# A change to a kernel

A Trainium2 kernel in raw Bass for eight cores. Each change is traced through the code before it is run; then its result is given, and at the end why.

## The inputs

From the reference program:

~~~python
kernel_name = 'mk_recurrent_d1_jaxref_4096_8bd208'
def setup_inputs(seed: int = 0):
    np.random.seed(seed)
    _w = jnp.asarray
    def _L0_attn_setup():
        import jax, jax.numpy as jnp
        import numpy as np
        D_MODEL = 4096
        NUM_HEADS = 32
        HEAD_DIM = D_MODEL // NUM_HEADS
        Q_LAT = 12
        KV_LAT = 4
        B, S = (2, 2048)
        key = jax.random.key(seed)
        ks = jax.random.split(key, 6)
        sc = lambda fan_in: 1.0 / np.sqrt(fan_in)
        return {'x': jax.random.normal(ks[0], (B, S, D_MODEL), jnp.float32), 'Wq_d': jax.random.normal(ks[1], (D_MODEL, Q_LAT), jnp.float32) * sc(D_MODEL), 'bq_d': jnp.zeros((Q_LAT,), jnp.float32), 'W_qk': jax.random.normal(ks[2], (Q_LAT, NUM_HEADS * KV_LAT), jnp.float32) * sc(Q_LAT), 'b_qk': jnp.zeros((NUM_HEADS * KV_LAT,), jnp.float32), 'Wkv_d': jax.random.normal(ks[3], (D_MODEL, KV_LAT), jnp.float32) * sc(D_MODEL), 'bkv_d': jnp.zeros((KV_LAT,), jnp.float32), 'Wv_u': jax.random.normal(ks[4], (KV_LAT, NUM_HEADS * HEAD_DIM), jnp.float32) * sc(KV_LAT), 'bv_u': jnp.zeros((NUM_HEADS * HEAD_DIM,), jnp.float32), 'Wo': jax.random.normal(ks[5], (NUM_HEADS * HEAD_DIM, D_MODEL), jnp.float32) * sc(NUM_HEADS * HEAD_DIM), 'bo': jnp.zeros((D_MODEL,), jnp.float32)}
    _L0_attn_in = _L0_attn_setup()
    def _L0_ffn_setup():
        import jax, jax.numpy as jnp
        import numpy as np
        N_EXPERTS = 28
        TOP_K = 2
        RANK = 8
        LORA_ALPHA = 16
        SCALING = LORA_ALPHA / RANK
        TEMP = 1.0
        key = jax.random.key(seed)
        ks = jax.random.split(key, 5)
        B, S, D_IN, D_OUT = (4, 2048, 4096, 4096)
        x = jax.random.normal(ks[0], (B, S, D_IN), dtype=jnp.float32)
        base_W = jax.random.normal(ks[1], (D_OUT, D_IN), dtype=jnp.float32) * (1.0 / np.sqrt(D_IN))
        gate_W = jax.random.normal(ks[2], (N_EXPERTS, D_IN), dtype=jnp.float32) * (1.0 / np.sqrt(D_IN))
        lora_A = jax.random.normal(ks[3], (N_EXPERTS, RANK, D_IN), dtype=jnp.float32) * (1.0 / np.sqrt(D_IN))
        lora_B = jax.random.normal(ks[4], (N_EXPERTS, D_OUT, RANK), dtype=jnp.float32) * 0.01
        return {'x': x, 'base_W': base_W, 'gate_W': gate_W, 'lora_A': lora_A, 'lora_B': lora_B}
    _L0_ffn_in = _L0_ffn_setup()
    _d = {
        "L0_attn_x": _L0_attn_in["x"],
        "L0_attn_Wq_d": _L0_attn_in["Wq_d"],
        "L0_attn_bq_d": _L0_attn_in["bq_d"],
        "L0_attn_W_qk": _L0_attn_in["W_qk"],
        "L0_attn_b_qk": _L0_attn_in["b_qk"],
        "L0_attn_Wkv_d": _L0_attn_in["Wkv_d"],
        "L0_attn_bkv_d": _L0_attn_in["bkv_d"],
        "L0_attn_Wv_u": _L0_attn_in["Wv_u"],
        "L0_attn_bv_u": _L0_attn_in["bv_u"],
        "L0_attn_Wo": _L0_attn_in["Wo"],
        "L0_attn_bo": _L0_attn_in["bo"],
        "L0_ffn_base_W": _L0_ffn_in["base_W"],
        "L0_ffn_gate_W": _L0_ffn_in["gate_W"],
        "L0_ffn_lora_A": _L0_ffn_in["lora_A"],
        "L0_ffn_lora_B": _L0_ffn_in["lora_B"],
    }
    _x0 = _d["L0_attn_x"]
    _d["L0_attn_x"] = jax.random.normal(jax.random.fold_in(jax.random.key(seed), 1), (4, 2048, 4096), dtype=_x0.dtype)
    del _x0
    return _d
~~~

## The kernel

This version passes the check below.

~~~python
import math
from contextlib import ExitStack
import numpy as np
import concourse.bass as bass
import concourse.mybir as mybir
from concourse.bass_utils import run_bass_kernel_spmd
F32 = mybir.dt.float32
BF16 = mybir.dt.bfloat16
F16 = mybir.dt.float16
AF = mybir.ActivationFunctionType
ALU = mybir.AluOpType
AX = mybir.AxisListType
FULL_CFG = dict(D=4096, T=1024, H=32, DH=128, QL=12, KL=4, E=28, R=8)
def build(cfg):
    D, T, H, DH = cfg["D"], cfg["T"], cfg["H"], cfg["DH"]
    QL, KL, E, R = cfg["QL"], cfg["KL"], cfg["E"], cfg["R"]
    KT = D // 128
    NT = T // 128
    ER = E * R
    N1 = 128
    N2 = ER - N1
    CH = 512
    EPS = 1e-5
    NLA = ER + E
    NKI = KT + 2
    XR, SQR = 12, 4
    PR = 5
    F1S = 26
    STEPS = 256
    UA, UT = 4, 52
    def step(u):
        return u // 128, (u // 64) % 2, (u // 16) % 4, u % 16
    ffn_at = [[] for _ in range(STEPS)]
    for g in range(STEPS // 16):
        for i, (s0, n) in enumerate(((0, 5), (5, 5), (10, 6))):
            lo = 0
            for k in range(n):
                hi = -(-NKI * (k + 1) // n)
                ffn_at[16 * g + s0 + k].append((UA + 3 * g + i, lo, hi))
                lo = hi
    unit_end = {blk[-1][0]: u for u, blk in enumerate(ffn_at)}
    extra_at = [[] for _ in range(STEPS)]
    ends = sorted(unit_end.values())
    extra_at[6].append(("k", 0, 0))
    m_step = ends[2:2 + KT]
    for m in range(KT):
        extra_at[m_step[m]].append(("m", m, 0))
    for ph in range(3):
        extra_at[64 * (ph + 1) + 3].append(("d", ph, 0))
    for n in range(13):
        at = max(133 + 7 * n, unit_end.get(4 * n + 2, 0) + 3)
        extra_at[min(u for u in ends if u >= at and u not in (193, 194, 195))].append(("f", n, 0))
    tail = [(UT + i, []) for i in range(2 * KT - UT)]
    tail[0][1].extend([("d", 3, 0), ("f", 0, 1)])
    for i, fs in ((1, ((1, 1), (2, 1))), (2, ((3, 1), (4, 1))), (3, ((5, 1), (6, 1))), (4, ((7, 1), (8, 1))),
                  (5, ((9, 1), (10, 1))), (6, ((11, 1), (12, 1))), (7, ((13, 0), (13, 1))), (8, ((14, 0),)),
                  (9, ((14, 1),)), (10, ((15, 0),)), (11, ((15, 1),))):
        tail[i][1].extend([("f", n, c) for n, c in fs])
    order = []
    for u in range(STEPS):
        order += [("s", u, 0), ("s", u, 1)] + extra_at[u]
    for _, ex in tail:
        order += ex
    pair = {e: i for i, e in enumerate(order)}
    finals = [e for e in order if e[0] == "f"]
    fin_no = {e: i for i, e in enumerate(finals)}
    NB = sum(e[0] == "f" for u in range(STEPS) for e in extra_at[u])
    def xbuf(i):
        return (i % 2, i // 2) if i < NB else (2 + (i - NB) % 5, (i - NB) // 5)
    nc = bass.Bass("TRN2", target_bir_lowering=False)
    dx = nc.dram_tensor("xT_own", [128, KT * T], F32, kind="ExternalInput")
    dxo = nc.dram_tensor("xT_oth", [128, KT * T], F32, kind="ExternalInput")
    dlatc = nc.dram_tensor("latc", [128, KT * 16], F32, kind="ExternalInput")
    dla = nc.dram_tensor("la", [128, KT * NLA], F32, kind="ExternalInput")
    dwqk = nc.dram_tensor("wqkz", [32, 8 * 128], F32, kind="ExternalInput")
    dwvu = nc.dram_tensor("wvuz", [128, H * 32], F32, kind="ExternalInput")
    dbias = nc.dram_tensor("biasv", [128, 1], F32, kind="ExternalInput")
    dbqk = nc.dram_tensor("bqkv", [128, 8], F32, kind="ExternalInput")
    dbo = nc.dram_tensor("bo", [128, KT], F32, kind="ExternalInput")
    dsel2 = nc.dram_tensor("sel2", [128, 128], F32, kind="ExternalInput")
    dsel8 = nc.dram_tensor("sel8", [32, 8], F32, kind="ExternalInput")
    did = nc.dram_tensor("idm", [128, 128], F32, kind="ExternalInput")
    dwo = nc.dram_tensor("wol", [KT, 128, 16 * 256], F32, kind="ExternalInput")
    dbw = nc.dram_tensor("bwl", [KT, 128, NKI * 128], F32, kind="ExternalInput")
    dout = nc.dram_tensor("outT", [KT, 128, T], F32, kind="ExternalOutput")
    es = ExitStack()
    with es:
        sbw = lambda st_, name, shape, dt: st_.enter_context(nc.sbuf_tensor(name, shape, dt))
        sbuf = lambda name, shape, dt: sbw(es, name, shape, dt)
        xb = sbuf("xb", [128, KT * T], BF16)
        bwr = sbuf("bwr", [128, 2 * NKI * 128], BF16)
        q1 = sbuf("q1", [128, 8 * CH], BF16)
        ckv4 = sbuf("ckv4", [128, 2 * T], BF16)
        kaug = sbuf("kaug", [128, 16 * 56], BF16)
        rstd = sbuf("rstd", [128, T], F32)
        hg1 = sbuf("hg1", [128, T], BF16)
        hg2 = sbuf("hg2", [128, T], BF16)
        wvuz = sbuf("wvuz_b", [128, H * 32], BF16)
        id_f = sbuf("id_f", [128, 128], F32)
        id_b = sbuf("id_b", [128, 128], BF16)
        sel2 = sbuf("sel2_f", [128, 128], F32)
        sel8 = sbuf("sel8_b", [32, 8], BF16)
        onesd = sbuf("onesd", [128, 128], BF16)
        ones8 = sbuf("ones8", [128, 8], BF16)
        biasv = sbuf("biasv_f", [128, 1], F32)
        ncs = sbuf("ncs", [128, 1], F32)
        bqk = sbuf("bqk_f", [128, 8], F32)
        bqkh = sbuf("bqkh", [128, 8], F32)
        bo_f = sbuf("bo_f", [128, KT], F32)
        boh = sbuf("boh", [128, KT], F32)
        f0a = sbuf("f0a", [128, 2 * CH], F16)
        f1a = sbuf("f1a", [128, 2 * CH], F16)
        es_q = ExitStack()
        q0 = sbw(es_q, "q0", [128, 8 * CH], BF16)
        es_q.close()
        es_xr = ExitStack()
        xr = [sbw(es_xr, "xr%d" % i, [128, 2 * CH], F32) for i in range(2)]
        es1 = ExitStack()
        latw = sbw(es1, "latw", [128, KT * 128], BF16)
        xsq = sbw(es1, "xsq", [128, SQR * T], BF16)
        la = sbw(es1, "la_b", [128, KT * NLA], BF16)
        xst = sbw(es1, "xst", [128, XR * T], BF16)
        mean_f = sbw(es1, "mean_f", [128, T], F32)
        var_f = sbw(es1, "var_f", [128, T], F32)
        lat_f = sbw(es1, "lat_f", [128, T], F32)
        h1_f = sbw(es1, "h1_f", [128, T], F32)
        h2_f = sbw(es1, "h2_f", [128, T], F32)
        latc = sbw(es1, "latc_b", [128, KT * 16], BF16)
        wqkz = sbw(es1, "wqkz_b", [32, 8 * 128], BF16)
        lt_f = sbw(es1, "lt_f", [128, NT * E], F32)
        mk1 = sbw(es1, "mk1", [128, NT * E], F32)
        mk2 = sbw(es1, "mk2", [128, NT * E], F32)
        msk = sbw(es1, "msk", [128, NT * E], F32)
        gtk = sbw(es1, "gtk", [128, NT * E], F32)
        gtx = sbw(es1, "gtx", [128, NT * ER], BF16)
        mrow = sbw(es1, "mrow", [128, 6 * NT], F32)
        es1.close()
        es_tail = ExitStack()
        xr += [sbw(es_tail, "xr%d" % i, [128, 2 * CH], F32) for i in range(2, 6)]
        tbuf2 = sbw(es_tail, "tbuf2", [128, 2 * CH], F32)
        xr += [sbw(es_tail, "xr6", [128, 2 * CH], F32)]
        es_tail.close()
        es2 = ExitStack()
        wor = sbw(es2, "wor", [128, 2 * 16 * 256], BF16)
        pbuf = sbw(es2, "pbuf", [128, PR * 2 * CH], BF16)
        abuf = sbw(es2, "abuf", [128, 2 * T], BF16)
        f0b = sbw(es2, "f0b", [128, 14 * CH], F16)
        f1b = sbw(es2, "f1b", [128, (F1S - 2) * CH], F16)
        mbuf = sbw(es2, "mbuf", [128, 2 * D], BF16)
        tbuf = sbw(es2, "tbuf", [128, 2 * CH], F32)
        es2.close()
        es_xr.close()
        arena = es.enter_context(nc.psum_tensor("arena", [128, 8 * CH], F32))
        sem = lambda name: es.enter_context(nc.semaphore(name))
        d_small, d_latc, d_la, d_cst = sem("d_small"), sem("d_latc"), sem("d_la"), sem("d_cst")
        d_x = [sem("d_x%d" % i) for i in range(8)]
        d_xo = [sem("d_xo%d" % i) for i in range(XR)]
        d_bw = [sem("d_bw0"), sem("d_bw1")]
        d_wo = [sem("d_wo0"), sem("d_wo1")]
        d_xr = [sem("d_xr%d" % i) for i in range(7)]
        d_out = [sem("d_out%d" % i) for i in range(7)]
        p_cs, p_mean, p_st, p_lora, p_tr = sem("p_cs"), sem("p_mean"), sem("p_st"), sem("p_lora"), sem("p_tr")
        p_sto, p_q, p_gx, p_ka, p_ffn = sem("p_sto"), sem("p_q"), sem("p_gx"), sem("p_ka"), sem("p_ffn")
        p_sc, p_av, p_m, p_d, p_f = sem("p_sc"), sem("p_av"), sem("p_m"), sem("p_d"), sem("p_f")
        a_sq, a_sqo, a_mean, a_msq, a_ln = sem("a_sq"), sem("a_sqo"), sem("a_mean"), sem("a_msq"), sem("a_ln")
        a_rstd, a_h, a_gexp, a_q, a_exp = sem("a_rstd"), sem("a_h"), sem("a_gexp"), sem("a_q"), sem("a_exp")
        a_th = sem("a_th")
        v_one, v_latw, v_cst, v_lat, v_var = sem("v_one"), sem("v_latw"), sem("v_cst"), sem("v_lat"), sem("v_var")
        v_cen, v_ck, v_lg, v_top, v_gdel = sem("v_cen"), sem("v_ck"), sem("v_lg"), sem("v_top"), sem("v_gdel")
        v_gtx, v_hg, v_ka, v_f, v_cko = sem("v_gtx"), sem("v_hg"), sem("v_ka"), sem("v_f"), sem("v_cko")
        v_lato, v_m, v_nd, v_rec, v_a = sem("v_lato"), sem("v_m"), sem("v_nd"), sem("v_rec"), sem("v_a")
        v_w, v_u, v_o = sem("v_w"), sem("v_u"), sem("v_o")
        def bank(k, n=1):
            return arena[:, k * CH:(k + n) * CH]
        def tok(c):
            return slice(c * CH, (c + 1) * CH)
        def ktile(buf, kt, n):
            return buf[:, kt * n:(kt + 1) * n]
        def fslot(mo, c, n=1):
            s = mo % (F1S if c else 16)
            lo, hi = (f1a, f1b) if c else (f0a, f0b)
            return lo[:, s * CH:(s + n) * CH] if s < 2 else hi[:, (s - 2) * CH:(s - 2 + n) * CH]
        def pslot(u, half):
            e = (2 * u + half) % PR
            return pbuf[:, e * 2 * CH:(e + 1) * 2 * CH]
        def qslot(c, hf, i2):
            return (q1 if c else q0)[:, (hf * 4 + i2) * CH:(hf * 4 + i2 + 1) * CH]
        def mslot(m):
            return mbuf[:, (m % 2) * D + (m // 2) * 256:(m % 2) * D + (m // 2 + 1) * 256]
        def tb(i):
            return tbuf if i < NB or (i - NB) % 2 == 0 else tbuf2
        def tb_last(i):
            return None if i == 0 or i == NB + 1 else i - 1 if i <= NB else i - 2
        def x_load(g, kt):
            g.dma_start(out=ktile(xb, kt, T), in_=dx.ap()[:, kt * T:(kt + 1) * T]).then_inc(d_x[kt % 8], 16)
        def bw_load(g, mo):
            g.dma_start(out=ktile(bwr, mo % 2, NKI * 128), in_=dbw.ap()[mo]).then_inc(d_bw[mo % 2], 16)
        def wo_load(g, m):
            g.dma_start(out=ktile(wor, m % 2, 16 * 256), in_=dwo.ap()[m]).then_inc(d_wo[m % 2], 16)
        def prog_gpsimd(g):
            g.dma_start(out=latc[:, :], in_=dlatc.ap()).then_inc(d_latc, 16)
            for kt in range(KT):
                if kt >= 8:
                    g.wait_ge(d_x[kt % 8], 16 * (kt // 8))
                x_load(g, kt)
            for i in range(4):
                w = KT // 4 * NLA
                g.dma_start(out=la[:, i * w:(i + 1) * w], in_=dla.ap()[:, i * w:(i + 1) * w]).then_inc(d_la, 16)
            g.dma_start(out=wqkz[:, :], in_=dwqk.ap()).then_inc(d_cst, 16)
            g.dma_start(out=id_b[:, :], in_=did.ap()).then_inc(d_cst, 16)
            g.dma_start(out=sel8[:, :], in_=dsel8.ap()).then_inc(d_cst, 16)
            bw_load(g, 0)
            bw_load(g, 1)
            for kt in range(KT):
                if kt >= XR:
                    g.wait_ge(p_sto, kt - XR + 1)
                g.dma_start(out=ktile(xst, kt % XR, T), in_=dxo.ap()[:, kt * T:(kt + 1) * T]
                            ).then_inc(d_xo[kt % XR], 16)
            g.dma_start(out=wvuz[:, :], in_=dwvu.ap()).then_inc(d_cst, 16)
            g.wait_ge(p_ffn, 2)
            bw_load(g, 2)
            g.wait_ge(p_sto, KT)
            g.wait_ge(v_cko, 4)
            g.wait_ge(v_ka, 1)
            wo_load(g, 0)
            wo_load(g, 1)
            used = [(-1, 0, 3)] + [(unit_end[2 * mo - 3], 0, mo) for mo in range(4, UT // 2)]
            used += [(m_step[m - 2], 1, m) for m in range(2, KT)]
            used += [(unit_end.get(2 * mo - 3, STEPS + mo), 0, mo) for mo in range(UT // 2, KT)]
            for _, what, n in sorted(used):
                if what == 0:
                    g.wait_ge(p_ffn, 2 * n - 2)
                    bw_load(g, n)
                else:
                    g.wait_ge(p_m, n - 1)
                    wo_load(g, n)
        def ffn_mm(t, unit, ki, k):
            mo, c = divmod(unit, 2)
            w = ktile(bwr, mo % 2, NKI * 128)[:, ki * 128:(ki + 1) * 128]
            if ki < KT:
                x = ktile(xb, ki, T)[:, tok(c)]
            elif ki == KT:
                x = hg1[:, tok(c)]
            else:
                w, x = w[0:N2], hg2[0:N2, tok(c)]
            return t.matmul(bank(k), w, x, start=(ki == 0), stop=(ki == NKI - 1), skip_group_check=True)
        def ffn_block(t, unit, lo, hi):
            mo = unit // 2
            if lo == 0:
                t.wait_ge(d_bw[mo % 2], 16 * (mo // 2 + 1))
                t.wait_ge(v_f, unit)
            for ki in range(lo, hi):
                mm = ffn_mm(t, unit, ki, 7)
            if hi == NKI:
                mm.then_inc(p_ffn, 1)
        def pair_free(t, e):
            i = pair[e]
            if i < 3:
                if i == 0:
                    t.wait_ge(a_q, 16)
                elif i == 1:
                    t.wait_ge(v_f, 3)
                else:
                    t.wait_ge(v_lato, 2)
                return
            kind, n, h = order[i - 3]
            if kind == "s":
                t.wait_ge(a_exp, 2 * n + h + 1)
            elif kind == "k":
                t.wait_ge(v_ka, 2)
            elif kind == "m":
                t.wait_ge(v_m, n + 1)
            elif kind == "d":
                t.wait_ge(v_rec, n + 1)
            else:
                t.wait_ge(v_u, 2 * fin_no[order[i - 3]] + 2)
        def pair_bank(e, b):
            return bank(2 * (pair[e] % 3) + b)
        def extra_mms(t, e):
            kind, n, c = e
            if kind == "k":
                t.wait_ge(v_cko, 4)
                pair_free(t, e)
                for kt in range(8):
                    mm = t.matmul(pair_bank(e, 0)[:, kt * 8:(kt + 1) * 8], ckv4[0:32, T + kt * 128:T + (kt + 1) * 128],
                                  sel8[:, :], start=True, stop=True, skip_group_check=True)
                mm.then_inc(p_ka, 1)
            elif kind == "m":
                t.wait_ge(d_wo[n % 2], 16 * (n // 2 + 1))
                if n == 0:
                    t.wait_ge(d_cst, 16 * 4)
                pair_free(t, e)
                for i2 in range(4):
                    for j in range(4):
                        h = (n % 2) * 16 + i2 * 4 + j
                        mm = t.matmul(pair_bank(e, 0)[32 * j:32 * j + 32, 0:256], wvuz[:, h * 32:(h + 1) * 32],
                                      ktile(wor, n % 2, 16 * 256)[:, (i2 * 4 + j) * 256:(i2 * 4 + j + 1) * 256],
                                      start=(i2 == 0), stop=(i2 == 3), skip_group_check=True)
                mm.then_inc(p_m, 1)
            elif kind == "d":
                t.wait_ge(v_nd, n + 1)
                pair_free(t, e)
                t.matmul(pair_bank(e, 0), sel2[:, :], tbuf[:, 0:CH], start=True, stop=True,
                         skip_group_check=True).then_inc(p_d, 1)
            else:
                t.wait_ge(v_a, 2 * c + 2)
                t.wait_ge(v_m, 2 * n + 2)
                pair_free(t, e)
                for b in range(2):
                    for hf in range(2):
                        mm = t.matmul(pair_bank(e, b), mbuf[:, hf * D + (2 * n + b) * 128:hf * D + (2 * n + b + 1) * 128],
                                      abuf[:, hf * T + c * CH:hf * T + (c + 1) * CH],
                                      start=(hf == 0), stop=(hf == 1), skip_group_check=True)
                mm.then_inc(p_f, 1)
        def scores(t, u):
            c, hf, i2, kt = step(u)
            if u == 0:
                t.wait_ge(v_ck, 2)
            if u == 8:
                t.wait_ge(v_cko, 4)
            for j in range(4):
                if j % 2 == 0:
                    pair_free(t, ("s", u, j // 2))
                mm = t.matmul(pair_bank(("s", u, j // 2), j % 2), ckv4[32 * j:32 * j + 6, kt * 128:(kt + 1) * 128],
                              qslot(c, hf, i2)[32 * j:32 * j + 6, :], start=True, stop=True, skip_group_check=True)
                if j % 2 == 1:
                    mm.then_inc(p_sc, 1)
        def av(t, u):
            c, hf, i2, kt = step(u)
            first, last = u % 64 == 0, u % 64 == 63
            if u == 0:
                t.wait_ge(v_ka, 1)
            if u == 8:
                t.wait_ge(v_ka, 2)
            if first and u > 0:
                t.wait_ge(v_nd, u // 64)
            t.wait_ge(a_exp, 2 * u + 2)
            for j in range(4):
                mm = t.matmul(bank(6)[32 * j:32 * j + 32, :], kaug[:, kt * 56 + 24 - 8 * i2:kt * 56 + 56 - 8 * i2],
                              pslot(u, j // 2)[:, (j % 2) * CH:(j % 2 + 1) * CH],
                              start=first, stop=last, skip_group_check=True)
            mm.then_inc(p_av, 1)
        def prog_tensor(t):
            t.wait_ge(v_one, 2)
            t.wait_ge(v_latw, 6)
            for kt in range(KT):
                mm = t.matmul(bank(6)[:, 0:8], ktile(latw, kt, 128), ones8[:, :],
                              start=(kt == 0), stop=(kt == KT - 1), skip_group_check=True)
            mm.then_inc(p_cs, 1)
            for kt in range(KT):
                t.wait_ge(d_x[kt % 8], 16 * (kt // 8 + 1))
                s0, s1 = kt == 0, kt == KT - 1
                for c in range(2):
                    mm = t.matmul(bank(c), onesd[:, :], ktile(xb, kt, T)[:, tok(c)], start=s0, stop=s1,
                                  skip_group_check=True)
                if s1:
                    mm.then_inc(p_mean, 1)
                for c in range(2):
                    t.matmul(bank(4 + c), ktile(latw, kt, 128), ktile(xb, kt, T)[:, tok(c)], start=s0, stop=s1,
                             skip_group_check=True)
                t.wait_ge(a_sq, kt + 1)
                for c in range(2):
                    mm = t.matmul(bank(2 + c), onesd[:, :], ktile(xsq, kt % SQR, T)[:, tok(c)], start=s0, stop=s1,
                                  skip_group_check=True)
                mm.then_inc(p_st, 1)
            t.wait_ge(d_la, 16 * 4)
            t.wait_ge(d_bw[0], 16)
            t.wait_ge(a_mean, 1)
            t.wait_ge(v_var, 1)
            for kt in range(KT):
                t.wait_ge(v_cen, kt + 1)
                w = ktile(la, kt, NLA)
                for c in range(2):
                    t.matmul(bank(2 + c), w[:, 0:N1], ktile(xb, kt, T)[:, tok(c)], start=(kt == 0), stop=(kt == KT - 1),
                             skip_group_check=True)
                for c in range(2):
                    mm = t.matmul(bank(c)[0:NLA - N1, :], w[:, N1:NLA], ktile(xb, kt, T)[:, tok(c)],
                                  start=(kt == 0), stop=(kt == KT - 1), skip_group_check=True)
                if kt == KT - 1:
                    mm.then_inc(p_lora, 1)
                ffn_mm(t, 0, kt, 7)
            units = [(1, ki, 2) for ki in range(KT)] + [(2, ki, 3) for ki in range(KT)]
            units_late = [(un, ki, k) for un, k in ((0, 7), (1, 2), (2, 3)) for ki in (KT, KT + 1)]
            units_late += [(3, ki, 7) for ki in range(NKI)]
            t.wait_ge(a_h, 1)
            done = 0
            for o in range(KT):
                if o < 18:
                    upto = -(-len(units) * (o + 1) // 18)
                    for un, ki, k in units[done:upto]:
                        if un == 2 and ki == 0:
                            t.wait_ge(d_bw[1], 16)
                        ffn_mm(t, un, ki, k)
                    done = upto
                else:
                    if o == 18:
                        t.wait_ge(v_hg, 4)
                        done = 0
                    upto = -(-len(units_late) * (o - 17) // 18)
                    for un, ki, k in units_late[done:upto]:
                        if un == 3 and ki == 0:
                            t.wait_ge(v_f, 1)
                        mm = ffn_mm(t, un, ki, k)
                        if ki == NKI - 1:
                            mm.then_inc(p_ffn, 1)
                    done = upto
                if o == 1:
                    t.wait_ge(v_lg, 1)
                    for tt in range(NT):
                        mm = t.transpose(bank(6)[:, tt * E:(tt + 1) * E], lat_f[0:E, tt * 128:(tt + 1) * 128],
                                         id_f[0:E, 0:E])
                    mm.then_inc(p_tr, 1)
                if o >= 2 and (o - 2) % 3 == 0 and o < 26:
                    n = (o - 2) // 3
                    if n == 0:
                        t.wait_ge(d_cst, 16 * 3)
                        t.wait_ge(v_ck, 2)
                        t.wait_ge(a_h, 2)
                        t.wait_ge(v_lg, 1)
                    else:
                        t.wait_ge(a_q, 2 * n)
                    for c in range(2):
                        mm = t.matmul(bank(c), wqkz[:, n * 128:(n + 1) * 128], ckv4[0:32, tok(c)], start=True, stop=True,
                                      skip_group_check=True)
                    mm.then_inc(p_q, 1)
                if o in (9, 11, 13, 15):
                    n = (o - 9) // 2
                    blk, c = divmod(n, 2)
                    if n == 0:
                        t.wait_ge(v_gtx, 1)
                    else:
                        t.wait_ge(v_hg, n)
                    w = (N1, N2)[blk]
                    for i in range(4):
                        tt = 4 * c + i
                        mm = t.matmul(bank(6)[0:w, i * 128:(i + 1) * 128],
                                      gtx[:, tt * ER + blk * N1:tt * ER + blk * N1 + w], id_b[:, :],
                                      start=True, stop=True, skip_group_check=True)
                    mm.then_inc(p_gx, 1)
                if o == 19:
                    for kt in range(8):
                        mm = t.matmul(bank(6)[:, kt * 8:(kt + 1) * 8], ckv4[0:32, kt * 128:(kt + 1) * 128], sel8[:, :],
                                      start=True, stop=True, skip_group_check=True)
                    mm.then_inc(p_ka, 1)
                if o == 0:
                    t.wait_ge(v_lat, 1)
                t.wait_ge(d_xo[o % XR], 16 * (o // XR + 1))
                t.wait_ge(a_sqo, o + 1)
                for c in range(2):
                    xo = ktile(xst, o % XR, T)[:, tok(c)]
                    s0, s1 = o == 0, o == KT - 1
                    t.matmul(bank(4 + c)[0:32, :], onesd[:, 0:32], xo, start=s0, stop=s1, skip_group_check=True)
                    t.matmul(bank(4 + c)[32:64, :], onesd[:, 0:32], ktile(xsq, o % SQR, T)[:, tok(c)], start=s0, stop=s1,
                             skip_group_check=True)
                    mm = t.matmul(bank(4 + c)[64:96, :], ktile(latw, o, 128)[:, 0:32], xo, start=s0, stop=s1,
                                  skip_group_check=True)
                mm.then_inc(p_sto, 1)
            for un, ki, k in units_late[done:]:
                mm = ffn_mm(t, un, ki, k)
            mm.then_inc(p_ffn, 1)
            for u in range(STEPS):
                for unit, lo, hi in ffn_at[u]:
                    ffn_block(t, unit, lo, hi)
                scores(t, u)
                if u >= 2:
                    av(t, u - 2)
                for e in extra_at[u]:
                    extra_mms(t, e)
            ffn_block(t, UT, 0, 10)
            av(t, STEPS - 2)
            ffn_block(t, UT, 10, 20)
            av(t, STEPS - 1)
            for unit, extras in tail:
                ffn_block(t, unit, 20 if unit == UT else 0, NKI)
                for e in extras:
                    extra_mms(t, e)
        def prog_scalar(s):
            for kt in range(KT):
                s.wait_ge(d_x[kt % 8], 16 * (kt // 8 + 1))
                if kt >= SQR:
                    s.wait_ge(p_st, kt - SQR + 1)
                s.activation(ktile(xsq, kt % SQR, T), ktile(xb, kt, T), AF.Square).then_inc(a_sq, 1)
            s.wait_ge(p_mean, 1)
            s.activation(mean_f[:, :], bank(0, 2), AF.Identity).then_inc(a_mean, 1)
            s.wait_ge(a_mean, 1)
            s.activation(var_f[:, :], mean_f[:, :], AF.Square).then_inc(a_msq, 1)
            s.wait_ge(v_var, 1)
            s.activation(var_f[:, :], var_f[:, :], AF.Ln).then_inc(a_ln, 1)
            s.wait_ge(a_ln, 1)
            s.activation(rstd[:, :], var_f[:, :], AF.Exp, scale=-0.5).then_inc(a_rstd, 1)
            def square_oth(o):
                s.wait_ge(d_xo[o % XR], 16 * (o // XR + 1))
                if o < SQR:
                    s.wait_ge(p_st, KT)
                else:
                    s.wait_ge(p_sto, o - SQR + 1)
                s.activation(ktile(xsq, o % SQR, T), ktile(xst, o % XR, T), AF.Square).then_inc(a_sqo, 1)
            for o in range(SQR):
                square_oth(o)
            s.wait_ge(p_lora, 1)
            s.activation(h1_f[:, :], bank(2, 2), AF.Identity).then_inc(a_h, 1)
            s.activation(h2_f[0:N2, :], bank(0, 2)[0:N2], AF.Identity).then_inc(a_h, 1)
            for o in range(SQR, KT):
                if o - SQR == 5:
                    s.wait_ge(v_gdel, 1)
                    s.activation(mrow[:, 5 * NT:6 * NT], mrow[:, 4 * NT:5 * NT], AF.Exp, scale=-1.0).then_inc(a_gexp, 1)
                if o - SQR >= 2 and (o - SQR - 2) % 3 == 0 and o - SQR < 26:
                    n = (o - SQR - 2) // 3
                    s.wait_ge(p_q, n + 1)
                    s.wait_ge(v_cst, 2)
                    for c in range(2):
                        s.activation(qslot(c, n // 4, n % 4), bank(c), AF.Identity, bias=bqkh[:, n:n + 1],
                                     scale=0.5).then_inc(a_q, 1)
                square_oth(o)
            s.wait_ge(p_sto, KT)
            s.wait_ge(p_tr, 1)
            s.activation(lat_f[0:32, :], bank(4, 2)[0:32], AF.Identity).then_inc(a_mean, 1)
            s.wait_ge(a_mean, 2)
            s.activation(var_f[0:32, :], lat_f[0:32, :], AF.Square).then_inc(a_msq, 1)
            s.wait_ge(v_var, 2)
            s.activation(var_f[0:32, :], var_f[0:32, :], AF.Ln).then_inc(a_ln, 1)
            s.wait_ge(a_ln, 2)
            s.activation(var_f[0:32, :], var_f[0:32, :], AF.Exp, scale=-0.5).then_inc(a_rstd, 1)
            def tanh(e):
                i = fin_no[e]
                _, n, c = e
                s.wait_ge(v_f, 2 * (2 * n + 1) + c + 1)
                if tb_last(i) is not None:
                    s.wait_ge(v_o, tb_last(i) + 1)
                s.activation(tb(i)[:, :], fslot(2 * n, c, 2), AF.Tanh, scale=0.5).then_inc(a_th, 1)
            s.wait_ge(p_lora, 1)
            for u in range(STEPS):
                for e in extra_at[u]:
                    if e[0] == "f":
                        if fin_no[e] == 0:
                            s.wait_ge(v_a, 2)
                        elif u >= 193:
                            s.wait_ge(v_a, 3)
                        tanh(e)
                for half in range(2):
                    k = 2 * u + half
                    s.wait_ge(p_sc, k + 1)
                    if k >= PR:
                        s.wait_ge(p_av, (k - PR) // 2 + 1)
                    p = 2 * (pair[("s", u, half)] % 3)
                    s.activation(pslot(u, half), bank(p, 2), AF.Exp).then_inc(a_exp, 1)
            s.wait_ge(v_a, 4)
            for _, extras in tail:
                for e in extras:
                    if e[0] == "f":
                        tanh(e)
        def centre(v, kt):
            v.tensor_tensor(ktile(xb, kt, T), ktile(xb, kt, T), mean_f[:, :], ALU.subtract).then_inc(v_cen, 1)
        def ffn_out(v, unit, k=7):
            mo, c = divmod(unit, 2)
            v.wait_ge(p_ffn, unit + 1)
            v.tensor_tensor(fslot(mo, c), bank(k), rstd[:, tok(c)], ALU.mult).then_inc(v_f, 1)
        def keys_rows(v, n, src):
            kg = kaug.ap().rearrange("p (g c) -> p g c", g=16)
            v.wait_ge(p_ka, n + 1)
            v.tensor_copy(kg[:, 8 * n:8 * n + 8, 24:32], src[:, 0:64].rearrange("p (g c) -> p g c", g=8)).then_inc(v_ka, 1)
        def av_out(v, ph):
            v.wait_ge(p_av, 64 * (ph + 1))
            if ph >= 2:
                v.wait_ge(v_o, NB if ph == 3 else sum(e[0] == "f" for u in range(193) for e in extra_at[u]))
            v.tensor_copy(tbuf[:, 0:CH], bank(6)).then_inc(v_nd, 1)
        def extra_out(v, e):
            kind, n, c = e
            src = bank(2 * (pair[e] % 3))
            if kind == "k":
                keys_rows(v, 1, src)
            elif kind == "m":
                v.wait_ge(p_m, n + 1)
                v.tensor_scalar(mslot(n), src[:, 0:256], 0.5, None, ALU.mult).then_inc(v_m, 1)
            elif kind == "d":
                v.wait_ge(p_d, n + 1)
                v.reciprocal(tbuf[:, CH:2 * CH], src).then_inc(v_rec, 1)
                v.wait_ge(v_rec, n + 1)
                c_, hf = divmod(n, 2)
                v.tensor_tensor(abuf[:, hf * T + c_ * CH:hf * T + (c_ + 1) * CH], tbuf[:, 0:CH], tbuf[:, CH:2 * CH],
                                ALU.mult).then_inc(v_a, 1)
            else:
                i = fin_no[e]
                w = tb(i)
                v.wait_ge(a_th, i + 1)
                v.scalar_tensor_tensor(w[:, :], w[:, :], 1.0, fslot(2 * n, c, 2), ALU.add, ALU.mult).then_inc(v_w, 1)
                v.wait_ge(p_f, i + 1)
                v.wait_ge(v_w, i + 1)
                for b in range(2):
                    wb = w[:, b * CH:(b + 1) * CH]
                    v.scalar_tensor_tensor(wb, bank(2 * (pair[e] % 3) + b), boh[:, 2 * n + b:2 * n + b + 1], wb,
                                           ALU.add, ALU.mult).then_inc(v_u, 1)
                v.wait_ge(v_u, 2 * i + 2)
                k, used = xbuf(i)
                v.wait_ge(d_xr[k], 16 * (used + 1))
                v.tensor_tensor(xr[k][:, :], w[:, :], xr[k][:, :], ALU.add).then_inc(v_o, 1)
        def prog_vector(v):
            v.memset(onesd[:, :], 1.0 / D).then_inc(v_one, 1)
            v.memset(ones8[:, :], 1.0).then_inc(v_one, 1)
            v.memset(latw[:, :], 0.0).then_inc(v_latw, 1)
            v.wait_ge(v_latw, 1)
            v.wait_ge(d_latc, 16)
            lw = latw.ap().rearrange("p (g c) -> p g c", g=KT)
            lc = latc.ap().rearrange("p (g c) -> p g c", g=KT)
            for j in range(4):
                v.tensor_copy(lw[:, :, 32 * j:32 * j + KL], lc[:, :, 0:KL]).then_inc(v_latw, 1)
            v.tensor_copy(lw[:, :, 8:8 + QL], lc[:, :, KL:16]).then_inc(v_latw, 1)
            v.memset(kaug[:, :], 0.0).then_inc(v_cst, 1)
            v.wait_ge(d_small, 16 * 5)
            v.tensor_scalar(bqkh[:, :], bqk[:, :], 0.5, None, ALU.mult).then_inc(v_cst, 1)
            v.tensor_scalar(boh[:, :], bo_f[:, :], 0.5, None, ALU.mult).then_inc(v_cst, 1)
            v.wait_ge(p_cs, 1)
            v.tensor_scalar(ncs[:, :], bank(6)[:, 0:1], -1.0, None, ALU.mult).then_inc(v_cst, 1)
            v.wait_ge(v_cst, 4)
            v.wait_ge(a_mean, 1)
            v.wait_ge(p_st, KT)
            v.scalar_tensor_tensor(lat_f[:, :], mean_f[:, :], ncs[:, 0:1], bank(4, 2), ALU.mult, ALU.add).then_inc(v_lat, 1)
            v.wait_ge(a_msq, 1)
            v.scalar_tensor_tensor(var_f[:, :], bank(2, 2), EPS, var_f[:, :], ALU.add, ALU.subtract).then_inc(v_var, 1)
            for kt in range(8):
                centre(v, kt)
            v.wait_ge(a_rstd, 1)
            v.wait_ge(v_lat, 1)
            v.tensor_tensor(lat_f[:, :], lat_f[:, :], rstd[:, :], ALU.mult).then_inc(v_ck, 1)
            v.wait_ge(v_ck, 1)
            v.tensor_scalar(ckv4[:, 0:T], lat_f[:, :], biasv[:, 0:1], None, ALU.add).then_inc(v_ck, 1)
            for kt in range(8, KT):
                centre(v, kt)
            v.wait_ge(p_lora, 1)
            v.wait_ge(v_ck, 2)
            v.tensor_tensor(lat_f[0:E, :], bank(0, 2)[96:96 + E], rstd[96:96 + E, :], ALU.mult).then_inc(v_lg, 1)
            v.wait_ge(p_tr, 1)
            v.tensor_copy(lt_f[:, :], bank(6)[:, 0:NT * E]).then_inc(v_top, 1)
            g3 = lambda b: b.ap().rearrange("p (t e) -> p t e", t=NT)
            row = lambda k: mrow[:, k * NT:(k + 1) * NT]
            spread = lambda k: row(k).unsqueeze(2).to_broadcast([128, NT, E])
            v.wait_ge(v_top, 1)
            v.reduce_max(row(0), g3(lt_f), axis=AX.X).then_inc(v_top, 1)
            v.wait_ge(v_top, 2)
            v.tensor_tensor(g3(mk1), g3(lt_f), spread(0), ALU.is_equal).then_inc(v_top, 1)
            v.wait_ge(v_top, 3)
            v.scalar_tensor_tensor(msk[:, :], mk1[:, :], -1e30, lt_f[:, :], ALU.mult, ALU.add).then_inc(v_top, 1)
            v.wait_ge(v_top, 4)
            v.reduce_max(row(1), g3(msk), axis=AX.X).then_inc(v_top, 1)
            v.wait_ge(v_top, 5)
            v.tensor_tensor(row(4), row(0), row(1), ALU.subtract).then_inc(v_gdel, 1)
            v.tensor_tensor(g3(mk2), g3(msk), spread(1), ALU.is_equal).then_inc(v_top, 1)
            v.wait_ge(a_gexp, 1)
            v.tensor_scalar(row(4), row(5), 1.0, None, ALU.add).then_inc(v_top, 1)
            v.wait_ge(v_top, 7)
            v.reciprocal(row(2), row(4)).then_inc(v_top, 1)
            v.wait_ge(v_top, 8)
            v.tensor_scalar(row(3), row(2), -2.0, 2.0, ALU.mult, ALU.add).then_inc(v_top, 1)
            v.scalar_tensor_tensor(g3(msk), g3(mk1), 2.0, spread(2), ALU.mult, ALU.mult).then_inc(v_top, 1)
            v.wait_ge(v_top, 10)
            v.tensor_tensor(g3(mk2), g3(mk2), spread(3), ALU.mult).then_inc(v_top, 1)
            v.wait_ge(v_top, 11)
            v.tensor_tensor(gtk[:, :], mk2[:, :], msk[:, :], ALU.add).then_inc(v_top, 1)
            v.wait_ge(v_top, 12)
            v.tensor_copy(gtx.ap().rearrange("p (a r) -> p a r", r=R),
                          gtk.ap().unsqueeze(2).to_broadcast([128, NT * E, R])).then_inc(v_gtx, 1)
            v.wait_ge(a_h, 2)
            for n in range(4):
                blk, c = divmod(n, 2)
                hg, hf, w = ((hg1, h1_f, N1), (hg2, h2_f, N2))[blk]
                v.wait_ge(p_gx, n + 1)
                v.tensor_tensor(hg[0:w, tok(c)], bank(6)[0:w], hf[0:w, tok(c)], ALU.mult).then_inc(v_hg, 1)
            ffn_out(v, 0, 7)
            keys_rows(v, 0, bank(6))
            ffn_out(v, 1, 2)
            ffn_out(v, 2, 3)
            v.wait_ge(p_sto, KT)
            v.wait_ge(a_msq, 2)
            v.scalar_tensor_tensor(var_f[0:32, :], bank(4, 2)[32:64], EPS, var_f[0:32, :], ALU.add,
                                   ALU.subtract).then_inc(v_var, 1)
            v.scalar_tensor_tensor(h1_f[0:32, :], lat_f[0:32, :], ncs[0:32, 0:1], bank(4, 2)[64:96], ALU.mult,
                                   ALU.add).then_inc(v_lato, 2)
            v.wait_ge(a_rstd, 2)
            v.wait_ge(v_lato, 2)
            v.tensor_tensor(h1_f[0:32, :], h1_f[0:32, :], var_f[0:32, :], ALU.mult).then_inc(v_lato, 1)
            v.wait_ge(v_lato, 3)
            v.tensor_scalar(ckv4[0:32, T:2 * T], h1_f[0:32, :], biasv[0:32, 0:1], None, ALU.add).then_inc(v_cko, 1)
            for j in range(1, 4):
                v.tensor_scalar(ckv4[32 * j:32 * j + 6, T:2 * T], h1_f[0:6, :], biasv[0:6, 0:1], None,
                                ALU.add).then_inc(v_cko, 1)
            ffn_out(v, 3, 7)
            for u in range(STEPS):
                for unit, lo, hi in ffn_at[u]:
                    if hi == NKI:
                        ffn_out(v, unit)
                if u >= 2 and (u - 2) % 64 == 63:
                    av_out(v, (u - 2) // 64)
                for e in extra_at[u]:
                    extra_out(v, e)
            av_out(v, 3)
            for unit, extras in tail:
                ffn_out(v, unit)
                for e in extras:
                    extra_out(v, e)
        def prog_sync(sy):
            for src, dst in ((did, id_f), (dsel2, sel2), (dbias, biasv), (dbqk, bqk), (dbo, bo_f)):
                sy.dma_start(out=dst[:, :], in_=src.ap()).then_inc(d_small, 16)
            def out_tiles(dram, e):
                _, n, c = e
                return dram.rearrange("m p t -> p m t")[:, 2 * n:2 * n + 2, tok(c)]
            def pair3(i):
                return xr[xbuf(i)[0]].ap().rearrange("p (m t) -> p m t", m=2)
            def res_load(i):
                _, n, c = finals[i]
                k, used = xbuf(i)
                if used > 0:
                    sy.wait_ge(d_out[k], 16 * used)
                sy.dma_start(out=pair3(i), in_=dx.ap().rearrange("p (m t) -> p m t", m=KT)[:, 2 * n:2 * n + 2, tok(c)]
                             ).then_inc(d_xr[k], 16)
            def out_store(i):
                sy.wait_ge(v_o, i + 1)
                sy.dma_start(out=out_tiles(dout.ap(), finals[i]), in_=pair3(i)).then_inc(d_out[xbuf(i)[0]], 16)
            sy.wait_ge(p_sc, STEPS)
            res_load(0)
            res_load(1)
            for i in range(NB):
                out_store(i)
                if i + 2 < NB:
                    res_load(i + 2)
            sy.wait_ge(p_m, KT)
            for i in range(NB, NB + 4):
                res_load(i)
            sy.wait_ge(p_av, STEPS)
            res_load(NB + 4)
            for i in range(NB, len(finals)):
                out_store(i)
                if i >= NB + 2 and i + 3 < len(finals):
                    res_load(i + 3)
            for k in range(7):
                sy.wait_ge(d_out[k], 16 * (1 + max(xbuf(i)[1] for i in range(len(finals)) if xbuf(i)[0] == k)))
        with nc.Block() as block:
            block.gpsimd(prog_gpsimd)
            block.tensor(prog_tensor)
            block.scalar(prog_scalar)
            block.vector(prog_vector)
            block.sync(prog_sync)
    return nc
def _host_layouts(cfg, inputs):
    D, T, H, DH = cfg["D"], cfg["T"], cfg["H"], cfg["DH"]
    QL, KL, E, R = cfg["QL"], cfg["KL"], cfg["E"], cfg["R"]
    KT = D // 128
    ER = E * R
    f32 = np.float32
    C = lambda a: np.ascontiguousarray(a, dtype=f32)
    ptile = lambda a: C(np.asarray(a).reshape(KT, 128, -1).transpose(1, 0, 2).reshape(128, -1))
    w = {}
    w["latc"] = ptile(np.concatenate([inputs["L0_attn_Wkv_d"], inputs["L0_attn_Wq_d"]], axis=1))
    lat = np.asarray(inputs["L0_ffn_lora_A"]).reshape(ER, D).T
    w["la"] = ptile(np.concatenate([lat, np.asarray(inputs["L0_ffn_gate_W"]).T], axis=1))
    wqk = np.asarray(inputs["L0_attn_W_qk"]).reshape(QL, 2, 4, 4, KL)
    bqk = np.asarray(inputs["L0_attn_b_qk"]).reshape(2, 4, 4, KL)
    wqkz = np.zeros((32, 8, 4, 32), f32)
    wqkz[8:8 + QL, :, :, 0:KL] = wqk.reshape(QL, 8, 4, KL)
    w["wqkz"] = wqkz.reshape(32, 8 * 128)
    bqkv = np.zeros((4, 32, 8), f32)
    bqkv[:, 0:KL, :] = bqk.reshape(8, 4, KL).transpose(1, 2, 0)
    w["bqkv"] = bqkv.reshape(128, 8)
    biasv = np.zeros((4, 32), f32)
    biasv[:, 0:KL] = np.asarray(inputs["L0_attn_bkv_d"])[None, :]
    biasv[:, 4:6] = 1.0
    biasv[0, 8:8 + QL] = np.asarray(inputs["L0_attn_bq_d"])
    w["biasv"] = biasv.reshape(128, 1)
    wvu = np.asarray(inputs["L0_attn_Wv_u"]).reshape(KL, 2, 4, 4, DH)
    bv = np.asarray(inputs["L0_attn_bv_u"]).reshape(2, 4, 4, DH)
    wvuz = np.zeros((DH, 2, 4, 4, 32), f32)
    for i in range(4):
        wvuz[:, :, i, :, 8 * i:8 * i + KL] = wvu[:, :, i].transpose(3, 1, 2, 0)
        wvuz[:, :, i, :, 8 * i + KL] = bv[:, i].transpose(2, 0, 1)
    w["wvuz"] = wvuz.reshape(DH, H * 32)
    w["bo"] = C(np.asarray(inputs["L0_attn_bo"]).reshape(KT, 128).T)
    sel2 = np.zeros((128, 128), f32)
    sel2[8 * (np.arange(128) // 8) + KL, np.arange(128)] = 1.0
    w["sel2"] = sel2
    sel8 = np.zeros((32, 8), f32)
    sel8[np.arange(KL), np.arange(KL)] = 1.0
    sel8[KL, KL:8] = 1.0
    w["sel8"] = sel8
    w["idm"] = np.eye(128, dtype=f32)
    wo = np.asarray(inputs["L0_attn_Wo"]).reshape(2, 16, DH, D // 256, 256)
    w["wol"] = C(wo.transpose(3, 0, 2, 1, 4).reshape(KT, DH, 16 * 256))
    bw = np.asarray(inputs["L0_ffn_base_W"]).reshape(KT, 128, KT, 128).transpose(0, 3, 2, 1)
    lbt = np.zeros((256, D), f32)
    lbt[0:ER] = np.asarray(inputs["L0_ffn_lora_B"]).transpose(0, 2, 1).reshape(ER, D)
    lbt = lbt.reshape(2, 128, KT, 128).transpose(2, 1, 0, 3)
    w["bwl"] = C(np.concatenate([bw, lbt], axis=2).reshape(KT, 128, (KT + 2) * 128))
    return w
def kernel(**inputs):
    cfg = FULL_CFG
    D, T = cfg["D"], cfg["T"]
    KT = D // 128
    x = np.asarray(inputs["L0_attn_x"], dtype=np.float32)
    B, S, _ = x.shape
    n_cores = 8
    w = _host_layouts(cfg, inputs)
    feat = lambda a: np.ascontiguousarray(a.T.reshape(KT, 128, T).transpose(1, 0, 2).reshape(128, KT * T))
    nc = build(cfg)
    in_maps = []
    for c in range(n_cores):
        b, q = c // 2, c % 2
        m = dict(w)
        m["xT_own"] = feat(x[b, q * T:(q + 1) * T, :])
        m["xT_oth"] = feat(x[b, (1 - q) * T:(2 - q) * T, :])
        in_maps.append(m)
    res = run_bass_kernel_spmd(nc, in_maps, core_ids=list(range(n_cores)))
    out = np.empty((B, S, D), dtype=np.float32)
    for c in range(n_cores):
        b, q = c // 2, c % 2
        out[b, q * T:(q + 1) * T, :] = res.results[c]["outT"].reshape(D, T).T
    return out
~~~

## The check

Each version is built for the chip and then run in the instruction-level simulator with its race detector on. The run must end, and the outputs must be finite and agree with the reference within bounds. A version can fail by a data race, a semaphore race, a deadlock, NaN or inf, wrong values, a read of memory that it has not written, or a refusal by the build. The simulator fills memory that was never written with NaN and refuses most reads of bytes that still belong to an earlier tile. The race detector takes semaphore waits and drains, with what follows from them, as order. Queue order serves between TensorE's matmuls and transposes, except in the row-tile case below; on another engine it does not order a compute instruction's write after an earlier compute instruction's read, whatever the distance. It also counts as data races, when nothing orders them, two engines on one PSUM bank and 32-partition quadrant, reads included; two matmuls from different row tiles of one tiling mode into one bank and quadrant; and two Pool instructions in which different Q7 cores both read or both write the same 16 partitions, the cores being counted from each operand's start partition. A wait on an engine's compute instruction covers its earlier compute instructions. Most reads of SBUF or PSUM bytes last written under another tensor's name are refused, padding included.

## Change 1, to the kernel above

~~~diff
--- before.py
+++ after.py
@@ -47,13 +47,14 @@
         extra_at[m_step[m]].append(("m", m, 0))
     for ph in range(3):
         extra_at[64 * (ph + 1) + 3].append(("d", ph, 0))
+    f_step = [u for u in range(136, STEPS) if u % 16 in (7, 12) and not 193 <= u <= 199][:13]
     for n in range(13):
-        at = max(133 + 7 * n, unit_end.get(4 * n + 2, 0) + 3)
-        extra_at[min(u for u in ends if u >= at and u not in (193, 194, 195))].append(("f", n, 0))
+        extra_at[f_step[n]].append(("f", n, 0))
+        assert n == 12 or f_step[n] > max(unit_end.get(4 * n + 2, 0), m_step[2 * n + 1]) + 1
     tail = [(UT + i, []) for i in range(2 * KT - UT)]
-    tail[0][1].extend([("d", 3, 0), ("f", 0, 1)])
-    for i, fs in ((1, ((1, 1), (2, 1))), (2, ((3, 1), (4, 1))), (3, ((5, 1), (6, 1))), (4, ((7, 1), (8, 1))),
-                  (5, ((9, 1), (10, 1))), (6, ((11, 1), (12, 1))), (7, ((13, 0), (13, 1))), (8, ((14, 0),)),
+    tail[0][1].append(("d", 3, 0))
+    for i, fs in ((1, ((0, 1), (1, 1))), (2, ((2, 1), (3, 1))), (3, ((4, 1), (5, 1))), (4, ((6, 1), (7, 1))),
+                  (5, ((8, 1), (9, 1))), (6, ((10, 1), (11, 1))), (7, ((12, 1), (13, 0))), (8, ((13, 1), (14, 0))),
                   (9, ((14, 1),)), (10, ((15, 0),)), (11, ((15, 1),))):
         tail[i][1].extend([("f", n, c) for n, c in fs])
     order = []
@@ -169,7 +170,7 @@
         v_cen, v_ck, v_lg, v_top, v_gdel = sem("v_cen"), sem("v_ck"), sem("v_lg"), sem("v_top"), sem("v_gdel")
         v_gtx, v_hg, v_ka, v_f, v_cko = sem("v_gtx"), sem("v_hg"), sem("v_ka"), sem("v_f"), sem("v_cko")
         v_lato, v_m, v_nd, v_rec, v_a = sem("v_lato"), sem("v_m"), sem("v_nd"), sem("v_rec"), sem("v_a")
-        v_w, v_u, v_o = sem("v_w"), sem("v_u"), sem("v_o")
+        v_w, v_u, v_o, v_dc = sem("v_w"), sem("v_u"), sem("v_o"), sem("v_dc")
         def bank(k, n=1):
             return arena[:, k * CH:(k + n) * CH]
         def tok(c):
@@ -271,7 +272,7 @@
             elif kind == "m":
                 t.wait_ge(v_m, n + 1)
             elif kind == "d":
-                t.wait_ge(v_rec, n + 1)
+                t.wait_ge(v_dc, n + 1)
             else:
                 t.wait_ge(v_u, 2 * fin_no[order[i - 3]] + 2)
         def pair_bank(e, b):
@@ -530,13 +531,13 @@
                 s.activation(tb(i)[:, :], fslot(2 * n, c, 2), AF.Tanh, scale=0.5).then_inc(a_th, 1)
             s.wait_ge(p_lora, 1)
             for u in range(STEPS):
-                for e in extra_at[u]:
-                    if e[0] == "f":
-                        if fin_no[e] == 0:
-                            s.wait_ge(v_a, 2)
-                        elif u >= 193:
-                            s.wait_ge(v_a, 3)
-                        tanh(e)
+                if u + 1 in f_step:
+                    n = f_step.index(u + 1)
+                    if n == 0:
+                        s.wait_ge(v_a, 2)
+                    elif u >= 193:
+                        s.wait_ge(v_a, 3)
+                    tanh(("f", n, 0))
                 for half in range(2):
                     k = 2 * u + half
                     s.wait_ge(p_sc, k + 1)
@@ -574,7 +575,9 @@
                 v.tensor_scalar(mslot(n), src[:, 0:256], 0.5, None, ALU.mult).then_inc(v_m, 1)
             elif kind == "d":
                 v.wait_ge(p_d, n + 1)
-                v.reciprocal(tbuf[:, CH:2 * CH], src).then_inc(v_rec, 1)
+                v.tensor_copy(tbuf[:, CH:2 * CH], src).then_inc(v_dc, 1)
+                v.wait_ge(v_dc, n + 1)
+                v.reciprocal(tbuf[:, CH:2 * CH], tbuf[:, CH:2 * CH]).then_inc(v_rec, 1)
                 v.wait_ge(v_rec, n + 1)
                 c_, hf = divmod(n, 2)
                 v.tensor_tensor(abuf[:, hf * T + c_ * CH:hf * T + (c_ + 1) * CH], tbuf[:, 0:CH], tbuf[:, CH:2 * CH],
~~~

### Trace

1. Hunks in order.
   - Schedule: `f_step` replaces the choice over `ends` for `("f", n, 0)`, with an assert that exempts n = 12.
   - `tail`: `("f", 0, 1)` moves from tail[0] to tail[1], and the later finals shift. This touches the order of `finals`, the f16 slots (`f0a`/`f0b`, `f1a`/`f1b`), the `pair` banks and `xr`.
   - New semaphore `v_dc`; `pair_free` for kind "d" waits on it.
   - ScalarE: `tanh` for final n is issued at step `f_step[n] - 1`, before that step's exps.
   - VectorE "d": a copy from PSUM to `tbuf[:, CH:2*CH]`, then a reciprocal in place.

2. `f_step` by hand. From 136 on, residue 7 gives 151, 167, 183, 215, 231, 247 (199 is excluded). Residue 12 gives 140, 156, 172, 188, 204, 220, 236, 252. Merged and cut at 13: 140, 151, 156, 167, 172, 183, 188, 204, 215, 220, 231, 236, 247. Thirteen entries, so `NB` = 13 and `fin_no[("f",12,0)]` = 12.

3. Does the assert stop the build? Unit 4+3g+i ends at 16g+4, 16g+9 or 16g+15. For n = 0: `m_step[1]` = ends[3] = 20, and 140 > 21. For n = 6: unit 26 ends at 121, 188 is greater. For n = 7: unit 30 ends at 143, against 204. For n = 9: unit 38 ends at 185, against 220. For n = 10: unit 42 ends at 207, against 231. For n = 11: unit 46 (g = 14, i = 0) ends at 228, and 236 > 229. All hold, so the build goes on. For n = 12 nothing is checked.

4. The "d" hunk. The copy takes a [128, 512] fp32 PSUM operand to SBUF, legal on VectorE. `v.wait_ge(v_dc, n + 1)` orders the in-place reciprocal after it, and `v.wait_ge(v_rec, n + 1)` orders the multiply. `pair_free` on `v_dc` lets TensorE rewrite the pair once the copy has finished; the reciprocal no longer reads PSUM. Does the copy overwrite tbuf's upper half while phase n-1's multiply still reads it? Between them VectorE passes `v.wait_ge(p_ffn, unit + 1)` for units whose TensorE block first waited `v_f` from a later VectorE instruction than that multiply. For phases 2 and 3 the `v_o` wait in `av_out` adds to it. The region is ordered.

5. `tbuf` against the earlier tanh. Final 0: ScalarE at u = 139 waits `v_a` 2, given by the "d" of step 131. Finals 1 to 6 run at u = 150 to 187 and wait `v_o` of the final before. `av_out(2)` at VectorE step 193 waits for `v_o` = count of finals below 193 = 7 (140 to 188). Final 7 is at ScalarE u = 203, which is >= 193, so it waits `v_a` 3, set at step 195. No overlap.

6. Can an early tanh starve the loop for small n? Final 1 is issued at u = 150 and waits `v_o` 1, from VectorE step 140. TensorE needs exps only up to about 139 for step 140, which ScalarE has already issued. The tightest gap is 5 steps (151 to 156), still enough. `v_f` need for n = 11 is 2*23+1 = 47, given by unit 46 at step 228, before 235. These progress.

7. Slot reuse at c = 0 (16 slots). Unit 32 (mo 16) writes slot 0 at step 153, after final 0 at 140. Unit 36 writes slot 2 at 175, after final 1 at 151. Unit 40 at 196 follows final 2 at 156. VectorE waited `a_th` and `v_w` for those finals, so both readers are behind it.

8. Final 12, the exempt one. Its tanh reads `fslot(24, 0, 2)`, mo 24 and 25, and waits `s.wait_ge(v_f, 2 * (2 * n + 1) + c + 1)` = 51. `v_f` reaches 51 only by `ffn_out` of unit 50. Unit 50 is 4 + 3*15 + 1, so g = 15, i = 1: steps 245 to 249. `unit_end[50]` = 249.

9. VectorE's own order: the last `ffn_out` before step 247 is unit 49 at step 244, so `v_f` is 50 (units 0 to 49). At step 247 comes `extra_out(("f",12,0))`, with `v.wait_ge(a_th, i + 1)` = 13. The thirteenth `a_th` is the increment of that same tanh. The tanh wants `v_f` 51, whose `ffn_out(50)` stands at VectorE step 249, behind this wait. VectorE waits on ScalarE and ScalarE on VectorE.

10. Is there another source of `v_f` or `a_th`? `a_th` is incremented only in `tanh`, once per final, and twelve precede. `v_f` is incremented only in `ffn_out`, once per unit. ScalarE stands at u = 246 before its exps, so TensorE also stops within the three score pairs and never reaches `ffn_block` of unit 50's last part at step 249. The former placement was max(217, 252), then end 255, after unit 50. The cycle is unconditional.

11. The tail, briefly. Unit 53 is mo 26, c = 1, slot 26 % 26 = 0, which holds mo 0. It is `tail[1]`, and `ffn_out(v, unit)` precedes that entry's extras. `("f", 0, 1)` now sits in tail[1], so slot 0 would be overwritten before its tanh and multiply read it. Formerly it sat in tail[0]. That would spoil values or race, but it is reached only after step 255.

12. Weighing: two faults. The slot overwrite in the tail lies after the cycle of steps 8 to 10, which stops ScalarE at 246 and VectorE at 247 on every schedule. No unordered access was found before that point. The forecast is a deadlock.

Verdict before the run: it deadlocks (chance of passing: 2 in 100).

### Result

The version deadlocked.

~~~text
DeadlockException: Deadlock detected!
simulate(): machine quiescent with 5 timeline(s) still parked — deadlock:
  Core 0: DVE waits for ACT, ACT waits for DVE.
  Core 0: DVE is stuck at I-9303 (EventSemaphore, just before kernel.py:589): a_th (Sem167) is 12 and must be >= 13. ACT I-8773 (Activation, kernel.py:531) would add 1, but comes 2 instructions after I-8771, where ACT is stuck; 19 more instructions would add to it.
  Core 0: ACT is stuck at I-8771 (EventSemaphore, just before kernel.py:531): v_f (Sem181) is 50 and must be >= 51. DVE I-9313 (TensorTensor, kernel.py:558) would add 1, but comes 10 instructions after I-9303, where DVE is stuck; 13 more instructions would add to it.
  Core 0: SP is stuck at I-9576 (EventSemaphore, just before kernel.py:720): v_o (Sem190) is 12 and must be >= 13. DVE I-9311 (TensorTensor, kernel.py:599) would add 1, but comes 8 instructions after I-9303, where DVE is stuck; 19 more instructions would add to it.
  Core 0: PE is stuck at I-6283 (EventSemaphore, just before kernel.py:325): a_exp (Sem166) is 492 and must be >= 493. ACT I-8776 (Activation, kernel.py:547) would add 1, but comes 5 instructions after I-8771, where ACT is stuck; 19 more instructions would add to it.
  Core 0: PL is stuck at I-280 (EventSemaphore, just before kernel.py:198): p_ffn (Sem151) is 50 and must be >= 52. PE I-6321 (Matmult, kernel.py:247) would add 1, but comes 38 instructions after I-6283, where PE is stuck; 13 more instructions would add to it.
~~~

## Trying a fix

Steps 8 to 10 found it: DVE lacks `a_th` 13 at step 247, while ACT's thirteenth tanh lacks `v_f` 51, from unit 50 at step 249. Final 12 must follow step 250. Step 11's slot overwrite also needs `("f", 0, 1)` back in `tail[0]`.

~~~diff
--- before.py
+++ after.py
@@ -48,11 +48,11 @@
     for ph in range(3):
         extra_at[64 * (ph + 1) + 3].append(("d", ph, 0))
-    f_step = [u for u in range(136, STEPS) if u % 16 in (7, 12) and not 193 <= u <= 199][:13]
+    f_step = [u for u in range(136, STEPS) if u % 16 in (7, 12) and not 193 <= u <= 199 and u != 247][:13]
     for n in range(13):
         extra_at[f_step[n]].append(("f", n, 0))
-        assert n == 12 or f_step[n] > max(unit_end.get(4 * n + 2, 0), m_step[2 * n + 1]) + 1
+        assert f_step[n] > max(unit_end.get(4 * n + 2, 0), m_step[2 * n + 1]) + 1
     tail = [(UT + i, []) for i in range(2 * KT - UT)]
-    tail[0][1].append(("d", 3, 0))
-    for i, fs in ((1, ((0, 1), (1, 1))), (2, ((2, 1), (3, 1))), (3, ((4, 1), (5, 1))), (4, ((6, 1), (7, 1))),
+    tail[0][1].extend([("d", 3, 0), ("f", 0, 1)])
+    for i, fs in ((1, ((1, 1),)), (2, ((2, 1), (3, 1))), (3, ((4, 1), (5, 1))), (4, ((6, 1), (7, 1))),
                   (5, ((8, 1), (9, 1))), (6, ((10, 1), (11, 1))), (7, ((12, 1), (13, 0))), (8, ((13, 1), (14, 0))),
                   (9, ((14, 1),)), (10, ((15, 0),)), (11, ((15, 1),))):
~~~

Final 12 moves to step 252, its tanh to 251, after `ffn_out(50)` at 249; the assert now covers it, since 252 > 250. `NB` stays 13 and the order of `finals` is unchanged, so `xr` and `tbuf` keep their roles. Slot 0 is read in `tail[0]`, before unit 53 rewrites it; slots 2 and 3 wait until unit 57 at the earliest. The remaining risk is a race in the shifted `pair` banks or the new copy, which the deadlock hid. Chance of passing: 90 in 100.

The patched version passed the check.

The run confirms the two schedule edits together; neither was tested alone, and the patched version was not run on a chip. It cures the cycle. "Final 12 must follow step 250" overstates: `ffn_out` precedes a step's extras, so step 249 would do, and `> 250` is the assert's margin. Given up are step 247 and the move of `("f", 0, 1)`. A larger even `F1S` could replace the second edit, if SBUF has room; it would do nothing for the cycle.

## Why change 1 failed

An engine stops at an unmet wait, so a consumer's step must not come before its producer's step in the same program. The rule comes from the code and the message. Before the change `unit_end.get(4 * n + 2, 0) + 3` kept it for every n; `n == 12 or` exempted one. A chip would be harmed too (not run): the Trainium skill's debugging page lists unsatisfiable semaphore waits as a cause of hangs.

The trace in hindsight. The forecast was right, and steps 8 to 10 decided it. Step 1 is wrong that the change touches the order of `finals` and with it `xr`: the finals come in the same sequence before and after, with `NB` 13 both times. What shifts is when they run, and with it the `pair` numbers. Step 11 overstates one detail: only the multiply follows `ffn_out` of unit 53 in VectorE's program; the tanh of `("f", 0, 1)` waits only for `v_a` 4, `v_f` 4 and `v_o` 13, so it is unordered against that write. The result settles that steps 3 to 6 raised no earlier stop: twelve tanhs ran and the asserts held. The second fault, in step 11, was never reached and no run showed it. Its count holds: unit 53 is mo 26, and 26 % 26 = 0, the slot of mo 0. The patched version lacks it, because `("f", 0, 1)` stands in `tail[0]`, ahead of the entry that ends unit 53.

To carry over. When a consumer is moved to an earlier step in a static multi-engine schedule, compute for every index, above all one that an assert exempts, the step at which its last input is produced. Check that the producer does not stand behind a wait on that consumer in its own engine's program.
